# Cross-attention tail and third-block Q/K projection: evacuations split between ScalarE and VectorE, per-tile x2 transposes, K projected before Q

A Trainium2 kernel in raw Bass, reviewed for correctness before it was run.

## The reference

~~~python
import numpy as np
import jax
import jax.numpy as jnp
def _softmax(x, axis=-1):
    return jax.nn.softmax(x, axis=axis)
def _gelu(x):
    return jax.nn.gelu(x, approximate=True)
def _silu(x):
    return jax.nn.silu(x)
def _sigmoid(x):
    return jax.nn.sigmoid(x)
def _layernorm(x, axis=-1, eps=1e-05):
    m = jnp.mean(x, axis=axis, keepdims=True)
    v = jnp.var(x, axis=axis, keepdims=True)
    return (x - m) / jnp.sqrt(v + eps)
def _scatter_add(tgt, idx, src, axis=0):
    return tgt.at[idx].add(src)
def _segment_sum(src, seg, n):
    return jax.ops.segment_sum(src, seg, n)
kernel_name = 'mk_decoder_postln_d1_seqx_r4_bfa84f'
def setup_inputs(seed: int=0):
    np.random.seed(seed)
    _w = jnp.asarray
    def _rec_inputs():
        import jax
        import jax.numpy as jnp
        _rk = jax.random.key(seed)
        x = -0.0002928 + 1 * jax.random.normal(jax.random.fold_in(_rk, 1), (8, 512, 256), jnp.float32)
        _lenS = 512 - jax.random.randint(jax.random.fold_in(_rk, 7), (8,), 0, max(1, 512 // 4) + 1, jnp.int32)
        _lenS2 = 512 - jax.random.randint(jax.random.fold_in(_rk, 8), (8,), 0, max(1, 512 // 4) + 1, jnp.int32)
        _ctx_1024P = jax.random.normal(jax.random.fold_in(_rk, 11), (8, 16, 256), jnp.float32)
        _ctx_1024c = jax.random.dirichlet(jax.random.fold_in(_rk, 511), 0.3 * jnp.ones((16,), jnp.float32), (8, 512))
        _ctx_1024t = jnp.einsum('bsk,bkd->bsd', _ctx_1024c, _ctx_1024P)
        _ctx_1024t = _ctx_1024t * jax.lax.rsqrt(jnp.mean(jnp.square(_ctx_1024t)) + 1e-12) * 0.953939
        ctx_1024 = -1.39393e-06 + 0.999914 * (_ctx_1024t + 0.3 * jax.random.normal(jax.random.fold_in(_rk, 611), (8, 512, 256), jnp.float32))
        return (x, ctx_1024)
    x, ctx_1024 = _rec_inputs()
    def _L0_attn_setup():
        import jax, jax.numpy as jnp
        import numpy as np
        DECAY = 0.99
        LR = 0.01
        def _reference_tuple_inner(x, Wk, bk, Wv, bv, Wq, bq, Wo, bo):
            B, S, D = x.shape
            M = Wk.shape[0]
            k = jnp.einsum('bsd,md->bsm', x, Wk) + bk
            v = jnp.einsum('bsd,md->bsm', x, Wv) + bv
            q = jnp.einsum('bsd,md->bsm', x, Wq) + bq
            def step(state, kvq):
                k_t, v_t, q_t = kvq
                out_t = jnp.einsum('bij,bj->bi', state, q_t)
                state = DECAY * state + LR * jnp.einsum('bi,bj->bij', v_t, k_t)
                return (state, out_t)
            state0 = jnp.zeros((B, M, M), x.dtype)
            xs = (jnp.swapaxes(k, 0, 1), jnp.swapaxes(v, 0, 1), jnp.swapaxes(q, 0, 1))
            state, outs = jax.lax.scan(step, state0, xs)
            outs = jnp.swapaxes(outs, 0, 1)
            y = jnp.einsum('bsm,dm->bsd', outs, Wo) + bo
            return (y, state)
        key = jax.random.key(seed)
        ks = jax.random.split(key, 6)
        B, S, D, M = (4, 1024, 256, 128)
        sD = 1.0 / np.sqrt(D)
        sM = 1.0 / np.sqrt(M)
        return {'x': jax.random.normal(ks[0], (B, S, D), dtype=jnp.float32), 'Wk': jax.random.uniform(ks[1], (M, D), jnp.float32, -sD, sD), 'bk': jnp.zeros((M,), jnp.float32), 'Wv': jax.random.uniform(ks[2], (M, D), jnp.float32, -sD, sD), 'bv': jnp.zeros((M,), jnp.float32), 'Wq': jax.random.uniform(ks[3], (M, D), jnp.float32, -sD, sD), 'bq': jnp.zeros((M,), jnp.float32), 'Wo': jax.random.uniform(ks[4], (D, M), jnp.float32, -sM, sM), 'bo': jnp.zeros((D,), jnp.float32)}
    _L0_attn_all = _L0_attn_setup()
    _L0_attn_in = {k: v for k, v in _L0_attn_all.items() if k in ('Wk', 'bk', 'Wv', 'bv', 'Wq', 'bq', 'Wo', 'bo')}
    del _L0_attn_all
    def _L0_xattn_setup():
        import jax, jax.numpy as jnp
        import numpy as np
        D_MODEL = 256
        N_HEADS = 16
        D_K = D_MODEL // N_HEADS
        key = jax.random.key(seed)
        ks = jax.random.split(key, 11)
        B, S = (2, 512)
        scale = 0.02
        inp = {'q': jax.random.normal(ks[0], (B, S, D_MODEL), jnp.float32), 'k': jax.random.normal(ks[1], (B, S, D_MODEL), jnp.float32), 'v': jax.random.normal(ks[2], (B, S, D_MODEL), jnp.float32), 'w_q': jax.random.normal(ks[3], (D_MODEL, D_MODEL), jnp.float32) * scale, 'b_q': jnp.zeros((D_MODEL,), jnp.float32), 'w_k': jax.random.normal(ks[4], (D_MODEL, D_MODEL), jnp.float32) * scale, 'b_k': jnp.zeros((D_MODEL,), jnp.float32), 'w_v': jax.random.normal(ks[5], (D_MODEL, D_MODEL), jnp.float32) * scale, 'b_v': jnp.zeros((D_MODEL,), jnp.float32), 'w_o': jax.random.normal(ks[6], (D_MODEL, D_MODEL), jnp.float32) * scale, 'b_o': jnp.zeros((D_MODEL,), jnp.float32)}
        return inp
    _L0_xattn_all = _L0_xattn_setup()
    _L0_xattn_in = {k: v for k, v in _L0_xattn_all.items() if k in ('w_q', 'b_q', 'w_k', 'b_k', 'w_v', 'b_v', 'w_o', 'b_o')}
    del _L0_xattn_all
    def _L0_ffn_setup():
        import jax, jax.numpy as jnp
        import numpy as np
        NUM_HEADS = 16
        TOP_K = 2
        key = jax.random.key(seed)
        ks = jax.random.split(key, 5)
        B, S, D, E = (4, 512, 256, 8)
        scale = 0.02
        return {'x': jax.random.normal(ks[0], (B, S, D), dtype=jnp.float32), 'W_qkv': jax.random.normal(ks[1], (D, 3 * D), dtype=jnp.float32) * scale, 'b_qkv': jnp.zeros((3 * D,), dtype=jnp.float32), 'W_gate': jax.random.normal(ks[2], (D, E), dtype=jnp.float32) * scale, 'b_gate': jnp.zeros((E,), dtype=jnp.float32), 'W_experts': jax.random.normal(ks[3], (E, D, D), dtype=jnp.float32) * scale, 'b_experts': jnp.zeros((E, D), dtype=jnp.float32)}
    _L0_ffn_all = _L0_ffn_setup()
    _L0_ffn_in = {k: v for k, v in _L0_ffn_all.items() if k in ('W_qkv', 'b_qkv', 'W_gate', 'b_gate', 'W_experts', 'b_experts')}
    del _L0_ffn_all
    return {'x': x, 'ctx_1024': ctx_1024, 'L0_attn_Wk': _L0_attn_in['Wk'], 'L0_attn_bk': _L0_attn_in['bk'], 'L0_attn_Wv': _L0_attn_in['Wv'], 'L0_attn_bv': _L0_attn_in['bv'], 'L0_attn_Wq': _L0_attn_in['Wq'], 'L0_attn_bq': _L0_attn_in['bq'], 'L0_attn_Wo': _L0_attn_in['Wo'], 'L0_attn_bo': _L0_attn_in['bo'], 'L0_xattn_w_q': _L0_xattn_in['w_q'], 'L0_xattn_b_q': _L0_xattn_in['b_q'], 'L0_xattn_w_k': _L0_xattn_in['w_k'], 'L0_xattn_b_k': _L0_xattn_in['b_k'], 'L0_xattn_w_v': _L0_xattn_in['w_v'], 'L0_xattn_b_v': _L0_xattn_in['b_v'], 'L0_xattn_w_o': _L0_xattn_in['w_o'], 'L0_xattn_b_o': _L0_xattn_in['b_o'], 'L0_ffn_W_qkv': _L0_ffn_in['W_qkv'], 'L0_ffn_b_qkv': _L0_ffn_in['b_qkv'], 'L0_ffn_W_gate': _L0_ffn_in['W_gate'], 'L0_ffn_b_gate': _L0_ffn_in['b_gate'], 'L0_ffn_W_experts': _L0_ffn_in['W_experts'], 'L0_ffn_b_experts': _L0_ffn_in['b_experts']}
def reference(x, ctx_1024, L0_attn_Wk, L0_attn_bk, L0_attn_Wv, L0_attn_bv, L0_attn_Wq, L0_attn_bq, L0_attn_Wo, L0_attn_bo, L0_xattn_w_q, L0_xattn_b_q, L0_xattn_w_k, L0_xattn_b_k, L0_xattn_w_v, L0_xattn_b_v, L0_xattn_w_o, L0_xattn_b_o, L0_ffn_W_qkv, L0_ffn_b_qkv, L0_ffn_W_gate, L0_ffn_b_gate, L0_ffn_W_experts, L0_ffn_b_experts):
    import jax
    import jax.numpy as jnp
    def _L0_attn_ref(x, Wk, bk, Wv, bv, Wq, bq, Wo, bo):
        import jax, jax.numpy as jnp
        import numpy as np
        DECAY = 0.99
        LR = 0.01
        def _reference_tuple_inner(x, Wk, bk, Wv, bv, Wq, bq, Wo, bo):
            B, S, D = x.shape
            M = Wk.shape[0]
            k = jnp.einsum('bsd,md->bsm', x, Wk) + bk
            v = jnp.einsum('bsd,md->bsm', x, Wv) + bv
            q = jnp.einsum('bsd,md->bsm', x, Wq) + bq
            def step(state, kvq):
                k_t, v_t, q_t = kvq
                out_t = jnp.einsum('bij,bj->bi', state, q_t)
                state = DECAY * state + LR * jnp.einsum('bi,bj->bij', v_t, k_t)
                return (state, out_t)
            state0 = jnp.zeros((B, M, M), x.dtype)
            xs = (jnp.swapaxes(k, 0, 1), jnp.swapaxes(v, 0, 1), jnp.swapaxes(q, 0, 1))
            state, outs = jax.lax.scan(step, state0, xs)
            outs = jnp.swapaxes(outs, 0, 1)
            y = jnp.einsum('bsm,dm->bsd', outs, Wo) + bo
            return (y, state)
        return _reference_tuple_inner(x, Wk, bk, Wv, bv, Wq, bq, Wo, bo)[0]
    def _L0_xattn_ref(q, k, v, w_q, b_q, w_k, b_k, w_v, b_v, w_o, b_o):
        import jax, jax.numpy as jnp
        import numpy as np
        D_MODEL = 256
        N_HEADS = 16
        D_K = D_MODEL // N_HEADS
        B, S, _ = q.shape
        def proj(x, w, b):
            return (x @ w.T + b).reshape(B, S, N_HEADS, D_K).transpose(0, 2, 1, 3)
        qh = proj(q, w_q, b_q)
        kh = proj(k, w_k, b_k)
        vh = proj(v, w_v, b_v)
        scores = jnp.einsum('bhqd,bhkd->bhqk', qh, kh) / jnp.sqrt(jnp.asarray(D_K, jnp.float32))
        attn = jax.nn.softmax(scores, axis=-1)
        out = jnp.einsum('bhqk,bhkd->bhqd', attn, vh)
        out = out.transpose(0, 2, 1, 3).reshape(B, S, D_MODEL)
        return out @ w_o.T + b_o
    def _L0_ffn_ref(x, W_qkv, b_qkv, W_gate, b_gate, W_experts, b_experts):
        import jax, jax.numpy as jnp
        import numpy as np
        NUM_HEADS = 16
        TOP_K = 2
        B, S, D = x.shape
        H = NUM_HEADS
        hd = D // H
        E = W_gate.shape[-1]
        qkv = (x @ W_qkv + b_qkv).reshape(B, S, 3, H, hd)
        q, k, v = (qkv[:, :, 0], qkv[:, :, 1], qkv[:, :, 2])
        attn = jnp.einsum('bqhd,bkhd->bhqk', q, k) / jnp.sqrt(jnp.asarray(hd, x.dtype))
        attn = jax.nn.softmax(attn, axis=-1)
        attn_out = jnp.einsum('bhqk,bkhd->bqhd', attn, v).reshape(B, S, D)
        gate = jax.nn.softmax(x @ W_gate + b_gate, axis=-1)
        top_g, top_i = jax.lax.top_k(gate, TOP_K)
        combine = jnp.sum(jax.nn.one_hot(top_i, E, dtype=x.dtype) * top_g[..., None], axis=2)
        expert_out = jnp.einsum('bsd,edf->bsef', x, W_experts) + b_experts
        moe_out = jnp.einsum('bsef,bse->bsf', expert_out, combine)
        return attn_out + moe_out
    x = _layernorm(x + _L0_attn_ref(x, L0_attn_Wk, L0_attn_bk, L0_attn_Wv, L0_attn_bv, L0_attn_Wq, L0_attn_bq, L0_attn_Wo, L0_attn_bo), axis=-1)
    x = _layernorm(x + _L0_xattn_ref(x, ctx_1024, ctx_1024, L0_xattn_w_q, L0_xattn_b_q, L0_xattn_w_k, L0_xattn_b_k, L0_xattn_w_v, L0_xattn_b_v, L0_xattn_w_o, L0_xattn_b_o), axis=-1)
    x = _layernorm(x + _L0_ffn_ref(x, L0_ffn_W_qkv, L0_ffn_b_qkv, L0_ffn_W_gate, L0_ffn_b_gate, L0_ffn_W_experts, L0_ffn_b_experts), axis=-1)
    return x
_drawn_inputs = setup_inputs
def setup_inputs(seed=0):
    import zlib
    import numpy as np
    out = dict(_drawn_inputs(seed))
    spreads = {'L0_attn_bk': (0.0, 0.1),
     'L0_attn_bv': (0.0, 0.1),
     'L0_attn_bq': (0.0, 0.359),
     'L0_attn_bo': (0.0, 0.1),
     'L0_xattn_b_q': (0.0, 0.8),
     'L0_xattn_b_k': (0.0, 0.8),
     'L0_xattn_b_v': (0.0, 0.1),
     'L0_xattn_b_o': (0.0, 0.1),
     'L0_ffn_b_qkv': (0.0, 0.1),
     'L0_ffn_b_gate': (0.0, 0.1),
     'L0_ffn_b_experts': (0.0, 0.327)}
    factors = {'L0_xattn_w_q': 8.0, 'L0_xattn_w_k': 8.0}
    for name, (base, spread) in spreads.items():
        noise = np.random.default_rng([zlib.crc32(name.encode()), seed]).standard_normal(out[name].shape)
        drawn = base * np.exp(spread * noise) if base else spread * noise
        out[name] = jnp.asarray(drawn.astype(out[name].dtype))
    for name, factor in factors.items():
        out[name] = (out[name] * factor).astype(out[name].dtype)
    return out
~~~

## The kernel before

This version passed the check below.

Parts that the change does not touch are left out, as marked.

~~~python
from contextlib import ExitStack
import concourse.bass as bass
from concourse import mybir
F32 = mybir.dt.float32
BF16 = mybir.dt.bfloat16
I32 = mybir.dt.int32
F32R = mybir.dt.float32r
ALU = mybir.AluOpType
ACT = mybir.ActivationFunctionType
AX_X = mybir.AxisListType.X
P = 128
B, T, D = 8, 512, 256
DC = D // P
TB = T // P
MEM = 128
H, HD = 16, 16
G, HG = 4, 4
E = 8
TERMS = 6
ROWS = TERMS * HD
SHIFT = 2
Q_PART = (0, 0, 1, 0, 2, 1)
K_PART = (0, 1, 0, 2, 0, 1)
EPS = 1e-5
DECAY, RATE = 0.99, 0.01
LAYERS = 2
STEPS = G * TB
MAXES = H * TB
AHEAD = (32, 24)
RESUME = (3, 0)
PER_STEP = (5, 4)
NEXT_STEP = 5
SHIFT_AFTER = {(0, 1): 6, (0, 2): 9}
NEXT_FROM = 10
MOE_TILES = TB * E // 2
MOE_LEAD = 3
MOE_EARLY = 12
MOE_BANK = [3, 5, 0, 1, 2, 4] * 2 + [4] * (MOE_TILES - MOE_EARLY)
BESIDE = ({2: "q1", 3: "k1", 4: "v1", 5: "s0", 6: "s1", 7: "s23", 8: "o1", 9: "y01", 10: "y23", 14: "x0", 15: "x1"},
          {0: "kc0", 1: "qc0", 2: 12, 3: "kc1", 4: "qc1", 5: 13, 7: 14, 9: 15})
NORM_AT = 11
# ... lines 42 to 81 left out
RING = {more: ring_places(more) for more in (False, True)}
RING_FIRST = {tile: n - len(first_tiles(0, 0)) for n, tile in enumerate(first_tiles(1, 0))}
RING_N = len(RING[True])
RING_LEAD = len(first_tiles(0, 0))
SPLIT = 2.0 ** 12 + 1
class Signal:
    def __init__(self, ctx, nc, name, per_batch, unit=1, start=0):
        self.sem = ctx.enter_context(nc.semaphore(name))
# ... lines 90 to 94 left out
def decoder(nc, x, xT, ctxT, w, out):
    with ExitStack() as ctx:
        def sb(name, shape, dt=F32):
            return ctx.enter_context(nc.sbuf_tensor(name, shape, dt))
        def sig(name, per_batch, unit=1, start=0):
            return Signal(ctx, nc, name, per_batch, unit, start)
        W = {name: sb("w_" + name, list(ap.shape)) for name, ap in w.items() if name != "we"}
# ... lines 102 to 110 left out
        A_AT = [0, 512, 896, 1152]
# ... lines 112 to 158 left out
        sc = ctx.enter_context(nc.psum_tensor("sc", [P, 4, 512], F32))
        mx = ctx.enter_context(nc.psum_tensor("mx", [P, 2, 512], F32))
        op = ctx.enter_context(nc.psum_tensor("op", [P, 512], F32))
        ms = ctx.enter_context(nc.psum_tensor("ms", [P, 512], F32))
# ... lines 163 to 166 left out
        const = sig("const", 0)
        fills = sig("fills", 0)
        x_in = sig("x_in", 1, 16)
        xT_in = sig("xT_in", 1, 16)
        ctx_in = sig("ctx_in", 1, 16)
        y_out = sig("y_out", 1, 16)
        y_free = sig("y_free", 1, start=1)
        stack_in = [sig(f"stack_in{c}", LAYERS * 2 * TERMS, 16, start=1) for c in range(DC)]
        shift_in = sig("shift_in", LAYERS * G, 16)
        proj1 = sig("proj1", 3)
        projc = sig("projc", 4)
        lin_s = sig("lin_s", 3)
        lin_o = sig("lin_o", 1)
        lin_y = sig("lin_y", 2)
        x1t = sig("x1t", DC)
        x2t = sig("x2t", DC)
        projq = sig("projq", DC)
        ring = sig("ring", RING_N)
        score = sig("score", LAYERS * STEPS * 2, start=1)
        pv = sig("pv", LAYERS * STEPS, start=1)
        ht = sig("ht", DC)
        cross_y = sig("cross_y", 2)
        proj3 = sig("proj3", 2 * DC)
        proj3v = sig("proj3v", 2)
        gate = sig("gate", 1)
        cT = sig("cT", 1)
        moe_b = sig("moe_b", 2)
        moe_t = sig("moe_t", MOE_TILES)
        qk1_out = sig("qk1_out", 2)
        kc_out = sig("kc_out", 2 * DC)
        o1_out = sig("o1_out", 1)
        x1t_out = sig("x1t_out", DC)
        x2t_out = sig("x2t_out", DC)
        qc_out = sig("qc_out", 2 * DC)
        exp_out = sig("exp_out", LAYERS * STEPS * 2, start=1)
        oT_out = sig("oT_out", LAYERS * G, start=1)
        ht_out = sig("ht_out", DC)
        qk3_out = sig("qk3_out", 4 * DC)
        g_exp = sig("g_exp", 1)
        cT_out = sig("cT_out", 1)
# ... lines 207 to 212 left out
        ln_step = [sig(f"ln_step{k}", 4 + 4 + 3 + 9) for k in range(3)]
        ln_out = [sig(f"ln_out{k}", TB) for k in range(3)]
        q_step = sig("q_step", 2 * DC * 3)
        k_step = sig("k_step", 2 * DC * 3)
# ... lines 217 to 225 left out
        EARLY = ("wq1", "wk1", "wv1", "bq1", "bk1", "bv1", "wo1", "bo1", "decay", "ident")
        LATE = tuple(n for n in w if n not in EARLY)
# ... lines 228 to 235 left out
        def _(sp):
# ... lines 237 to 288 left out
            for name in LATE:
                sp.dma_start(we_all[:] if name == "we" else W[name][:], w[name]).then_inc(w_late.sem, 16)
            for c in range(DC):
                stack(0, 0, c)
# ... lines 293 to 297 left out
        def _(pe):
            def mm(dst, lhsT, rhs, first, last):
                return nc.tensor.matmul(dst, lhsT, rhs, start=first, stop=last, skip_group_check=True)
            def project(dst, wt, src, cols):
                for c in range(DC):
                    last = mm(dst, wt[:, c, cols], src[:, c, :], c == 0, c == DC - 1)
# ... lines 304 to 314 left out
            def spare(task, n):
# ... lines 316 to 324 left out
                elif task in ("s0", "s1", "s23"):
# ... lines 326 to 330 left out
                    for i in map(int, task[1:]):
                        last = mm(ms[:, at:at + T - i * P], k1T[:, i * P:i * P + P], q1T[:, i * P:T], True, True)
                        at += T - i * P
                    last.then_inc(lin_s.sem, 1)
                elif task == "o1":
                    pe.wait_ge(a1_out.sem, a1_out.after(n, 3))
                    for i in range(TB):
                        last = mm(ms[:, i * P:T], v1[:, i, :], a1[:, A_AT[i]:A_AT[i] + T - i * P], i == 0, i == TB - 1)
                    last.then_inc(lin_o.sem, 1)
                elif task in ("y01", "y23"):
                    if task == "y01":
# ... lines 342 to 344 left out
                    for j, t in enumerate(map(int, task[1:])):
                        last = mm(ms[:, j * D:j * D + D], o1T[:, t * P:t * P + P], W["wo1"][:], True, True)
                    last.then_inc(lin_y.sem, 1)
                elif task in ("x0", "x1"):
                    c = int(task[1])
                    if c == 0:
                        pe.wait_ge(ln_out[0].sem, ln_out[0].after(n, TB))
                    else:
                        pe.wait_ge(x1t_out.sem, x1t_out.after(n, 1))
# ... lines 354 to 361 left out
            def cross_v(n, half):
                pe.wait_ge(ctx_in.sem, ctx_in.after(n, 1))
                project_rows(V2_BANK[half], D, ctxT_s, W["wv2"], slice(0, D), (2 * half, 2 * half + 1)) \
                    .then_inc(projc.sem, 1)
            def ring_tile(b, tile, more, e=None):
                kind, elt, layer, n = tile
                at = ring_at(tile, more)
# ... lines 369 to 381 left out
                else:
                    pe.wait_ge(oT_out.sem, oT_out.after(e, layer * G + n + 1))
                    for t in range(TB):
                        last = nc.tensor.transpose(bank[:, t * P:t * P + P], oT[:, t * P:t * P + P], ident[:])
                last.then_inc(ring.sem, 1)
            def scores(b, layer, s, pair):
                g, kb = s // TB, s % TB
# ... lines 389 to 392 left out
                for j in range(2):
                    h = HG * g + 2 * pair + j
                    last = mm(sc[:, 2 * pair + j, :], ks[0:ROWS + SHIFT, h, kb * P:kb * P + P],
                              qs[0:ROWS + SHIFT, h, :], True, True)
                last.then_inc(score.sem, 1)
            def values(b, layer, s):
                g, kb = s // TB, s % TB
# ... lines 400 to 402 left out
                for j in range(HG):
                    last = mm(op[32 * j:32 * j + 32, :], v2[layer][:, kb, HG * g + j, :], probs[:, s % 2, j, :],
                              kb == 0, kb == TB - 1)
                last.then_inc(pv.sem, 1)
            def mixture(b, n):
                t, pair = n // (E // 2), n % (E // 2)
# ... lines 409 to 416 left out
                else:
                    pe.wait_ge(qk3_out.sem, qk3_out.after(b, {3: 4, 5: 6, 0: 8}[MOE_BANK[n]]))
                for k, (i, j) in enumerate(((0, 0), (1, 0), (0, 1))):
                    for c in range(DC):
                        last = mm(bank, x2T_part[i][:, c, t * P:t * P + P].bitcast(F32R),
                                  we_part[j][:, c, 2 * pair * D:2 * pair * D + 2 * D].bitcast(F32R),
                                  k == 0 and c == 0, k == 2 and c == DC - 1)
                last.then_inc(moe_t.sem, 1)
            def steps(b, layer, more):
                for s in range(STEPS):
# ... lines 427 to 441 left out
                    if isinstance(task, int):
                        if more and task == 12:
                            pe.wait_ge(qc_out.sem, qc_out.after(b + 1, 2))
                        if more and task == 13:
                            pe.wait_ge(qc_out.sem, qc_out.after(b + 1, 4))
                        mixture(b, task)
# ... lines 448 to 459 left out
            def turn(b, more):
                pe.wait_ge(exp_out.sem, exp_out.after(b, 0))
                steps(b, 0, more)
                pe.wait_ge(exp_out.sem, exp_out.after(b, STEPS * 2))
                pe.wait_ge(ring_out.sem, ring_out.after(b, ring_at(("heads", 0, 0, G - 1), more) + 1))
                for c in range(DC):
                    transpose_rows(sc[:, c, :], heads, c).then_inc(ht.sem, 1)
                pe.wait_ge(ht_out.sem, ht_out.after(b, DC))
                for h in range(2):
                    project_rows(sc[:, 2 + h, :], D, headsT, W["wo2"], slice(0, D), (2 * h, 2 * h + 1)).then_inc(cross_y.sem, 1)
                if more:
                    pe.wait_ge(x1t_out.sem, x1t_out.after(b + 1, DC))
                    cross_v(b + 1, 0)
                    pe.wait_ge(oT_out.sem, oT_out.after(b, G))
                    cross_v(b + 1, 1)
                pe.wait_ge(ln_out[1].sem, ln_out[1].after(b, TB))
                for c in range(DC):
                    transpose_rows(sc[:, c, :], x2, c).then_inc(x2t.sem, 1)
                pe.wait_ge(x2t_out.sem, x2t_out.after(b, DC))
                if more:
                    pe.wait_ge(vc_out.sem, vc_out.after(b + 1, 2))
                else:
                    pe.wait_ge(oT_out.sem, oT_out.after(b, G))
                w3 = W["wqkv3"]
                for n, bank in enumerate(QK3_BANK):
                    c, k = n // 2, n % 2
                    project(bank, w3, x2T, slice(k * D + c * P, k * D + c * P + P)).then_inc(proj3.sem, 1)
                    if n == 1:
                        project_rows(ms, E, x2T, W["wg"], slice(0, E), range(TB)).then_inc(gate.sem, 1)
                pe.wait_ge(qk3_out.sem, qk3_out.after(b, 2))
                for h in range(2):
                    project_rows(sc[:, 1 + h, :], D, x2T, w3, slice(2 * D, 3 * D), (2 * h, 2 * h + 1)).then_inc(proj3v.sem, 1)
                pe.wait_ge(x_cut.sem, x_cut.after(b, 3))
                for n in range(MOE_LEAD):
                    mixture(b, n)
                tiles = first_tiles(0, 1)
                ring_tile(b, tiles[0], more)
                pe.wait_ge(g_step.sem, g_step.after(b, 12))
                for t in range(TB):
                    last = nc.tensor.transpose(ms[:, t * P:t * P + P], comb[:, t, :], ident[:])
                last.then_inc(cT.sem, 1)
                for tile in tiles[1:3]:
                    ring_tile(b, tile, more)
                pe.wait_ge(cT_out.sem, cT_out.after(b, 1))
                for h in range(2):
                    if h == 1:
                        pe.wait_ge(moe_b_out.sem, moe_b_out.after(b, 1))
                    for j in range(2):
                        t = 2 * h + j
                        last = mm(ms[:, j * D:j * D + D], combT[:, t * P:t * P + P], W["be"][:], True, True)
                    last.then_inc(moe_b.sem, 1)
                    if h == 0:
                        for tile in tiles[3:5]:
                            ring_tile(b, tile, more)
                done = MOE_LEAD
                for n, tile in enumerate(tiles[5:]):
                    ring_tile(b, tile, more)
                    if n % 2 == 0 and done < MOE_EARLY:
                        mixture(b, done)
                        done += 1
                while done < MOE_EARLY:
                    mixture(b, done)
                    done += 1
# ... lines 523 to 548 left out
        def _(act):
            def copy(dst, src, bias=None, scale=1.0):
                if bias is None:
                    return nc.scalar.activation(dst, src, ACT.Copy)
                return nc.scalar.activation(dst, src, ACT.Identity, bias=bias, scale=scale)
            def cut(name, c, bank, bias, scale, done):
                copy(part_f[name][:, c, :], bank, bias[:, c:c + 1], scale).then_inc(done.sem, 1)
                copy(part[name][:, c, 0, :], bank, bias[:, c:c + 1], scale).then_inc(done.sem, 1)
            def spare(task, n):
                if task in ("q1", "k1"):
                    act.wait_ge(proj1.sem, proj1.after(n, 1 + (task == "k1")))
                    dst, bias = (q1T, "bq1") if task == "q1" else (k1T, "bk1")
                    copy(dst[:], ms[:], W[bias][:, 0:1]).then_inc(qk1_out.sem, 1)
                elif task == "o1":
                    act.wait_ge(lin_o.sem, lin_o.after(n, 1))
                    copy(o1T[:], ms[:]).then_inc(o1_out.sem, 1)
                elif task in ("x0", "x1"):
                    c = int(task[1])
                    act.wait_ge(x1t.sem, x1t.after(n, c + 1))
                    copy(x1T[:, c, :], ms[:]).then_inc(x1t_out.sem, 1)
                elif task in ("kc0", "kc1", "qc0", "qc1"):
                    c = int(task[2])
                    act.wait_ge(stack_in[c].sem, stack_in[c].after(n, 0))
                    if task[0] == "k":
                        act.wait_ge(projc.sem, projc.after(n, 2 + c + 1))
                        cut("k", c, ms[:], W["bk2"], 1.0, kc_out)
                    else:
                        act.wait_ge(projq.sem, projq.after(n, c + 1))
                        cut("q", c, ms[:], bq2, HD ** -0.5, qc_out)
            def exps(b, layer, s, pair):
                act.wait_ge(score.sem, score.after(b, (layer * STEPS + s) * 2 + pair + 1))
                if pair == 0:
                    act.wait_ge(pv.sem, pv.after(b, layer * STEPS + max(s - 1, 0)))
                nc.scalar.activation(probs[:, s % 2, 2 * pair:2 * pair + 2, :], sc[:, 2 * pair:2 * pair + 2, :],
                                     ACT.Exp).then_inc(exp_out.sem, 1)
            def group_out(b, layer, g, more):
                act.wait_ge(pv.sem, pv.after(b, layer * STEPS + TB * g + TB))
                if g >= 1:
                    act.wait_ge(ring.sem, ring.after(b, ring_at(("heads", 0, layer, g - 1), more) + 1))
                copy(oT[:], op[:]).then_inc(oT_out.sem, 1)
            def mixture(b, n):
                t, pair = n // (E // 2), n % (E // 2)
                bank = ms[:] if MOE_BANK[n] == 4 else op[:] if MOE_BANK[n] == 5 else sc[:, MOE_BANK[n], :]
                act.wait_ge(moe_t.sem, moe_t.after(b, n + 1))
                act.wait_ge(acc.sem, acc.after(b, 2 + 2 * max(n - 3, 0)))
                for j in range(2):
                    e = 2 * pair + j
                    nc.scalar.activation(moe[:, n % 4, j * D:j * D + D], bank[:, j * D:j * D + D], ACT.Copy,
                                         scale=comb[:, t, e:e + 1]).then_inc(moe_out.sem, 1)
            def steps(b, layer, more):
                for s in range(STEPS + 1):
                    if s < STEPS:
                        exps(b, layer, s, 0)
                    task = beside(layer, s - 1, more)
                    if isinstance(task, int):
                        mixture(b, task)
                    elif task:
                        spare(task, b + 1)
                    if s < STEPS:
                        exps(b, layer, s, 1)
                    if s % TB == 0 and s >= 1:
                        group_out(b, layer, s // TB - 1, more)
            def turn(b, more):
                steps(b, 0, more)
                for c in range(DC):
                    act.wait_ge(ht.sem, ht.after(b, c + 1))
                    copy(headsT[:, c, :], sc[:, c, :]).then_inc(ht_out.sem, 1)
                for c in range(DC):
                    act.wait_ge(x2t.sem, x2t.after(b, c + 1))
                    copy(x2T[:, c, :], sc[:, c, :]).then_inc(x2t_out.sem, 1)
                for n, bank in enumerate(QK3_BANK):
                    c = n // 2
                    act.wait_ge(stack_in[c].sem, stack_in[c].after(b, 2 * TERMS))
                    act.wait_ge(proj3.sem, proj3.after(b, n + 1))
                    if n % 2 == 0:
                        cut("q", c, bank, bq3, HD ** -0.5, qk3_out)
                    else:
                        cut("k", c, bank, W["bk3"], 1.0, qk3_out)
                    if n == 1:
                        act.wait_ge(g_step.sem, g_step.after(b, 3))
                        nc.scalar.activation(g_e[:], g_l[:], ACT.Exp).then_inc(g_exp.sem, 1)
                act.wait_ge(cT.sem, cT.after(b, 1))
                copy(combT[:], ms[:]).then_inc(cT_out.sem, 1)
                for h in range(2):
                    act.wait_ge(moe_b.sem, moe_b.after(b, h + 1))
                    act.wait_ge(acc.sem, acc.after(b, 0))
                    copy(moe[:, h, :], ms[:]).then_inc(moe_b_out.sem, 1)
                for n in range(MOE_EARLY):
                    mixture(b, n)
                steps(b, 1, more)
            for signal in (exp_out, moe_out, oT_out):
                signal.prime(act)
            for name in EARLY:
                if name not in ("wq1", "wk1", "ident"):
                    act.dma_start(W[name][:], w[name]).then_inc(w_in.sem, 16)
            act.wait_ge(w_in.sem, 16 * len(EARLY))
            nc.scalar.copy(identb[:], ident[:]).then_inc(const.sem, 1)
            for task in BESIDE[0].values():
                spare(task, 0)
            act.wait_ge(w_late.sem, 16 * len(LATE))
            nc.scalar.mul(bq2[:], W["bq2"][:], HD ** -0.5).then_inc(const.sem, 1)
            nc.scalar.mul(bq3[:], W["bq3"][:], HD ** -0.5).then_inc(const.sem, 1)
            act.wait_ge(const.sem, 3)
            for task in BESIDE[1].values():
                if not isinstance(task, int):
                    spare(task, 0)
            with act.Fori(0, B - 1) as b:
                turn(b, True)
            turn(B - 1, False)
        @block.vector
        def _(dve):
            def spare(task, n):
# ... lines 661 to 665 left out
                elif task in ("s0", "s1", "s23"):
                    dve.wait_ge(lin_s.sem, lin_s.after(n, ("s0", "s1", "s23").index(task) + 1))
                    at = 0
                    for i in map(int, task[1:]):
                        wide = T - i * P
                        last = nc.vector.tensor_tensor(a1[:, A_AT[i]:A_AT[i] + wide], ms[:, at:at + wide],
                                                       W["decay"][:, 0:wide], ALU.mult)
                        at += wide
                    last.then_inc(a1_out.sem, 1)
                elif task in ("y01", "y23"):
                    h = int(task == "y23")
# ... lines 677 to 680 left out
                elif task in ("qc0", "qc1"):
                    cut(n, 0, int(task[2]), qc_out)
            def values_in(n, dst, bank, h, bias, signal, done):
                dve.wait_ge(signal.sem, signal.after(n, done))
                return nc.vector.tensor_tensor(
                    dst[:, 2 * h:2 * h + 2, :, 0:HD], bank.rearrange("p (n h d) -> p n h d", n=2, h=H),
                    bias[:].rearrange("p (o h d) -> p o h d", o=1, h=H).broadcast_to([P, 2, H, HD]), ALU.add)
            def cross_v(n):
                for h in range(2):
                    values_in(n, v2[0], V2_BANK[h], h, W["bv2"], projc, h + 1).then_inc(vc_out.sem, 1)
            def high(dst, rest, src, signal, at):
                nc.vector.scalar_tensor_tensor(out=rest[:], in0=src[:], scalar=SPLIT, in1=src[:],
                                               op0=ALU.mult, op1=ALU.subtract).then_inc(signal.sem, 1)
                dve.wait_ge(signal.sem, at)
                nc.vector.scalar_tensor_tensor(out=dst[:].bitcast(F32R), in0=src[:], scalar=SPLIT, in1=rest[:],
                                               op0=ALU.mult, op1=ALU.subtract).then_inc(signal.sem, 1)
            def layer_norm(k, n, dst):
                step = ln_step[k]
                for t in range(TB):
                    dve.wait_ge(res_out[k].sem, res_out[k].after(n, t // 2 + 1))
                    nc.vector.bn_stats(stats[:, t, :], res[:, t, :]).then_inc(step.sem, 1)
                for t in range(TB):
                    dve.wait_ge(step.sem, step.after(n, t + 1))
                    stand(dve, "dve")
                    nc.vector.bn_aggr(mv[:, t, :], stats[:, t, :]).then_inc(step.sem, 1)
                dve.wait_ge(step.sem, step.after(n, 8))
                nc.vector.tensor_scalar(var[:], mv[:, :, 1], EPS, None, ALU.add).then_inc(step.sem, 1)
                dve.wait_ge(step.sem, step.after(n, 9))
                nc.vector.tensor_scalar(seed[:], var[:].bitcast(I32), 1, None, ALU.logical_shift_right) \
                    .then_inc(step.sem, 1)
                dve.wait_ge(step.sem, step.after(n, 10))
                nc.vector.tensor_scalar(rstd_i[:], seed[:], -1.0, float(0x5F3759DF), ALU.mult, ALU.add) \
                    .then_inc(step.sem, 1)
                guess = rstd_i[:].bitcast(F32)
                for i in range(3):
                    m = 11 + 3 * i
                    dve.wait_ge(step.sem, step.after(n, m))
                    nc.vector.scalar_tensor_tensor(out=newton[:, 0, :], in0=guess, scalar=-0.5, in1=guess,
                                                   op0=ALU.mult, op1=ALU.mult).then_inc(step.sem, 1)
                    dve.wait_ge(step.sem, step.after(n, m + 1))
                    nc.vector.tensor_tensor(newton[:, 1, :], newton[:, 0, :], var[:], ALU.mult).then_inc(step.sem, 1)
                    dve.wait_ge(step.sem, step.after(n, m + 2))
                    nc.vector.scalar_tensor_tensor(out=rstd[:, i, :], in0=newton[:, 1, :], scalar=1.5, in1=guess,
                                                   op0=ALU.add, op1=ALU.mult).then_inc(step.sem, 1)
                    guess = rstd[:, i, :]
                dve.wait_ge(step.sem, step.after(n, 20))
                for t in range(TB):
                    nc.vector.tensor_scalar(dst[:, t, :], res[:, t, :], mv[:, t, 0:1], rstd[:, 2, t:t + 1],
                                            ALU.subtract, ALU.mult).then_inc(ln_out[k].sem, 1)
            def cut(n, layer, c, done):
                m = (layer * DC + c) * 3
                dve.wait_ge(done.sem, done.after(n, (2 if layer == 0 else 4) * c + 2))
                if m:
                    dve.wait_ge(q_step.sem, q_step.after(n, m))
                nc.vector.tensor_tensor(part_r["q"][:], part_f["q"][:, c, :], part["q"][:, c, 0, :], ALU.subtract) \
                    .then_inc(q_step.sem, 1)
                dve.wait_ge(q_step.sem, q_step.after(n, m + 1))
                nc.vector.tensor_copy(part["q"][:, c, 1, :], part_r["q"][:]).then_inc(q_step.sem, 1)
                dve.wait_ge(q_step.sem, q_step.after(n, m + 2))
                nc.vector.tensor_tensor(part["q"][:, c, 2, :], part_r["q"][:], part["q"][:, c, 1, :], ALU.subtract) \
                    .then_inc(q_step.sem, 1)
            def ring_tile(b, tile, more, e=None):
                kind, elt, layer, n = tile
                at = ring_at(tile, more)
                e = b + elt if e is None else e
                bank = mx[:, at % 2, :]
                dve.wait_ge(ring.sem, ring.after(b, at + 1))
                if kind == "max":
                    nc.vector.tensor_reduce(maxes[:, n:n + 1], bank, AX_X, ALU.max).then_inc(ring_out.sem, 1)
                    g, size = n // (HG * TB), HG * TB
                    if n % size == size - 1:
                        m = maxes[:, g * size:(g + 1) * size]
                        dve.wait_ge(ring_out.sem, ring_out.after(b, at + 1))
                        nc.vector.tensor_scalar(shift_n[:, g, 0:size], m, -1.0, None, ALU.mult).then_inc(shift_cut.sem, 1)
                        dve.wait_ge(shift_cut.sem, shift_cut.after(e, (layer * G + g) * SHIFT + 1))
                        nc.vector.scalar_tensor_tensor(out=shift_n[:, g, size:2 * size], in0=m, scalar=-1.0,
                                                       in1=shift_n[:, g, 0:size], op0=ALU.mult,
                                                       op1=ALU.subtract).then_inc(shift_cut.sem, 1)
                elif kind == "shift":
                    nc.vector.tensor_copy(shift_r[:, n, :], bank[0:SHIFT * HG * TB, 0:P // 2].bitcast(BF16)) \
                        .then_inc(ring_out.sem, 1)
                else:
                    v = bank.rearrange("p (n h d) -> p n h d", n=TB, h=HG)
                    nc.vector.reciprocal(rsum[:, n % 2], v[:, :, :, HD]).then_inc(rs.sem, 1)
                    dve.wait_ge(rs.sem, rs.after(b, layer * G + n + 1))
                    dst = heads[:, :, n * HG * HD:(n + 1) * HG * HD].rearrange("p n (h d) -> p n h d", h=HG)
                    nc.vector.tensor_tensor(dst, v[:, :, :, 0:HD],
                                            rsum[:, n % 2].rearrange("p n (h o) -> p n h o", o=1).broadcast_to([P, TB, HG, HD]),
                                            ALU.mult).then_inc(ring_out.sem, 1)
# ... lines 770 to 809 left out
                nc.vector.tensor_tensor(tied[:], other, mine, ALU.is_equal).then_inc(g_step.sem, 1)
                g_wait(b, 8)
                earlier = W["earlier"][:].rearrange("p (o m) -> p o m", o=1).broadcast_to([P, TB, E * E])
                nc.vector.tensor_tensor(tied[:].rearrange("p n e m -> p n (e m)"),
                                        tied[:].rearrange("p n e m -> p n (e m)"), earlier, ALU.mult) \
                    .then_inc(g_step.sem, 1)
                g_wait(b, 9)
                nc.vector.tensor_tensor(above[:], above[:], tied[:], ALU.add).then_inc(g_step.sem, 1)
                g_wait(b, 10)
                nc.vector.tensor_reduce(rank[:], above[:], AX_X, ALU.add).then_inc(g_step.sem, 1)
                g_wait(b, 11)
                nc.vector.scalar_tensor_tensor(out=comb[:, :, 0:E], in0=rank[:], scalar=2.0, in1=g_p[:],
                                               op0=ALU.is_lt, op1=ALU.mult).then_inc(g_step.sem, 1)
            def turn(b, more):
                steps(b, 0, more)
                dve.wait_ge(x1b_out.sem, x1b_out.after(b, 1))
                if more:
                    dve.wait_ge(ln_out[0].sem, ln_out[0].after(b + 1, TB))
                for h in range(2):
                    dve.wait_ge(cross_y.sem, cross_y.after(b, h + 1))
                    nc.vector.tensor_tensor(res[:, 2 * h:2 * h + 2, :], sc[:, 2 + h, :].rearrange("p (n d) -> p n d", n=2),
                                            x1b[:, 2 * h:2 * h + 2, :], ALU.add).then_inc(res_out[1].sem, 1)
                layer_norm(1, b, x2)
                if more:
                    cross_v(b + 1)
                dve.wait_ge(x2t_out.sem, x2t_out.after(b, DC))
                high(x2T_part[0], x_rest, x2T, x_cut, x_cut.after(b, 1))
                cut(b, 1, 0, qk3_out)
                combine(b)
                for h in range(2):
                    values_in(b, v2[1], sc[:, 1 + h, :], h, W["bv3"], proj3v, h + 1).then_inc(v3_out.sem, 1)
                cut(b, 1, 1, qk3_out)
                for tile in first_tiles(0, 1):
                    ring_tile(b, tile, more)
                steps(b, 1, more)
                dve.wait_ge(acc.sem, acc.after(b, 2 + 2 * MOE_TILES))
                dve.wait_ge(ring_out.sem, ring_out.after(b, ring_at(("heads", 0, 1, G - 1), more) + 1))
                for h in range(2):
                    nc.vector.tensor_tensor(res[:, 2 * h:2 * h + 2, :], heads[:, 2 * h:2 * h + 2, :],
                                            x2[:, 2 * h:2 * h + 2, :], ALU.add).then_inc(res_out[2].sem, 1)
                dve.wait_ge(y_free.sem, y_free.after(b, 0))
                layer_norm(2, b, y)
            for n in range(LAYERS):
                nc.vector.memset(v2[n][:, :, :, HD:32], 1.0).then_inc(fills.sem, 1)
# ... lines 854 to 856 left out
            for task in BESIDE[0].values():
                spare(task, 0)
                if task == "y23":
                    layer_norm(0, 0, x1)
            dve.wait_ge(w_late.sem, 16 * len(LATE))
            high(we_part[0], w_rest, we_all, w_cut, 1)
# ... lines 863 to 867 left out
            for tile in first_tiles(1, 0):
                ring_tile(0, tile, None, e=0)
            with dve.Fori(0, B - 1) as b:
                turn(b, True)
            turn(B - 1, False)
        @block.gpsimd
        def _(pool):
            def input_bias(n):
                pool.wait_ge(x_in.sem, x_in.after(n, 1))
                nc.gpsimd.tensor_tensor(x_s[:], x_s[:],
                                        W["bo1"][:].rearrange("p (o d) -> p o d", o=1).broadcast_to([P, TB, D]),
                                        ALU.add).then_inc(xb_out.sem, 1)
            def cut(n, layer, c, done, at):
                m = (layer * DC + c) * 3
                pool.wait_ge(done.sem, done.after(n, at))
                if m:
                    pool.wait_ge(k_step.sem, k_step.after(n, m))
# ... lines 885 to 887 left out
                stand(pool, "pool")
                nc.gpsimd.tensor_copy(part["k"][:, c, 1, :], part_r["k"][:]).then_inc(k_step.sem, 1)
                pool.wait_ge(k_step.sem, k_step.after(n, m + 2))
                nc.gpsimd.tensor_tensor(part["k"][:, c, 2, :], part_r["k"][:], part["k"][:, c, 1, :], ALU.subtract) \
                    .then_inc(k_step.sem, 1)
            def turn(b, more):
                pool.wait_ge(ln_out[0].sem, ln_out[0].after(b, TB))
                nc.gpsimd.tensor_tensor(x1b[:], x1[:],
                                        W["bo2"][:].rearrange("p (o d) -> p o d", o=1).broadcast_to([P, TB, D]),
                                        ALU.add).then_inc(x1b_out.sem, 1)
                if more:
                    input_bias(b + 1)
                pool.wait_ge(x_cut.sem, x_cut.after(b, 2))
                nc.gpsimd.tensor_tensor(x2T_part[1][:].bitcast(F32R), x2T[:], x2T_part[0][:], ALU.subtract).then_inc(x_cut.sem, 1)
                for c in range(DC):
                    cut(b, 1, c, qk3_out, 4 * c + 4)
                for h in range(2):
                    pool.wait_ge(moe_b_out.sem, moe_b_out.after(b, h + 1))
                    nc.gpsimd.tensor_tensor(x2[:, 2 * h:2 * h + 2, :], x2[:, 2 * h:2 * h + 2, :],
                                            moe[:, h, :].rearrange("p (n d) -> p n d", n=2), ALU.add).then_inc(acc.sem, 1)
                for n in range(MOE_TILES):
                    t = n // (E // 2)
                    for j in range(2):
                        pool.wait_ge(moe_out.sem, moe_out.after(b, 2 * n + j + 1))
                        pool.wait_ge(acc.sem, acc.after(b, 2 + 2 * n + j))
                        nc.gpsimd.tensor_tensor(x2[:, t, :], x2[:, t, :], moe[:, n % 4, j * D:j * D + D], ALU.add) \
                            .then_inc(acc.sem, 1)
                    if more and n in (MOE_EARLY - 1, MOE_EARLY):
                        c = n - (MOE_EARLY - 1)
                        cut(b + 1, 0, c, kc_out, 2 * c + 2)
                pool.wait_ge(ln_out[2].sem, ln_out[2].after(b, TB))
                stand(pool, "pool")
                nc.gpsimd.dma_start(out[bass.ds(b, 1)].rearrange("o (n p) d -> p (o n) d", p=P), y[:]) \
# ... lines 921 to 927 left out
            for c in range(DC):
                cut(0, 0, c, kc_out, 2 * c + 2)
            pool.wait_ge(w_late.sem, 16 * len(LATE))
            pool.wait_ge(w_cut.sem, 2)
# ... lines 932 to 939 left out
def kernel(**inputs):
# ... lines 941 to 973 left out
    ap = {n: nc.dram_tensor(n, a.shape, F32, kind="ExternalInput").ap() for n, a in arrays.items()}
    out = nc.dram_tensor("out_0", x.shape, F32, kind="ExternalOutput").ap()
# ... lines 976 to 979 left out
~~~

## The change

The change shortens the serial stretch between cross-attention and the third block. ScalarE and VectorE each evacuate one of the two transposed banks, for `headsT` and for `x2T`. PE starts transposing `x2` as each normalised tile appears, and the residual add is interleaved with `bn_stats`. K is projected and cut before Q so that the slower GpSimd cut starts earlier, with the `qk3_out` counts moved to match.

~~~diff
--- before.py
+++ after.py
@@ -178,9 +178,9 @@
         lin_s = sig("lin_s", 3)
         lin_o = sig("lin_o", 1)
         lin_y = sig("lin_y", 2)
         x1t = sig("x1t", DC)
-        x2t = sig("x2t", DC)
+        x2t = sig("x2t", 1)
         projq = sig("projq", DC)
         ring = sig("ring", RING_N)
         score = sig("score", LAYERS * STEPS * 2, start=1)
         pv = sig("pv", LAYERS * STEPS, start=1)
@@ -471,19 +471,21 @@
                     pe.wait_ge(x1t_out.sem, x1t_out.after(b + 1, DC))
                     cross_v(b + 1, 0)
                     pe.wait_ge(oT_out.sem, oT_out.after(b, G))
                     cross_v(b + 1, 1)
-                pe.wait_ge(ln_out[1].sem, ln_out[1].after(b, TB))
-                for c in range(DC):
-                    transpose_rows(sc[:, c, :], x2, c).then_inc(x2t.sem, 1)
+                for t in range(TB):
+                    pe.wait_ge(ln_out[1].sem, ln_out[1].after(b, t + 1))
+                    for c in range(DC):
+                        last = nc.tensor.transpose(sc[:, c, t * P:(t + 1) * P], x2[:, t, c * P:(c + 1) * P], ident[:])
+                last.then_inc(x2t.sem, 1)
                 pe.wait_ge(x2t_out.sem, x2t_out.after(b, DC))
                 if more:
                     pe.wait_ge(vc_out.sem, vc_out.after(b + 1, 2))
                 else:
                     pe.wait_ge(oT_out.sem, oT_out.after(b, G))
                 w3 = W["wqkv3"]
                 for n, bank in enumerate(QK3_BANK):
-                    c, k = n // 2, n % 2
+                    c, k = n // 2, 1 - n % 2
                     project(bank, w3, x2T, slice(k * D + c * P, k * D + c * P + P)).then_inc(proj3.sem, 1)
                     if n == 1:
                         project_rows(ms, E, x2T, W["wg"], slice(0, E), range(TB)).then_inc(gate.sem, 1)
                 pe.wait_ge(qk3_out.sem, qk3_out.after(b, 2))
@@ -609,19 +611,17 @@
                     if s % TB == 0 and s >= 1:
                         group_out(b, layer, s // TB - 1, more)
             def turn(b, more):
                 steps(b, 0, more)
-                for c in range(DC):
-                    act.wait_ge(ht.sem, ht.after(b, c + 1))
-                    copy(headsT[:, c, :], sc[:, c, :]).then_inc(ht_out.sem, 1)
-                for c in range(DC):
-                    act.wait_ge(x2t.sem, x2t.after(b, c + 1))
-                    copy(x2T[:, c, :], sc[:, c, :]).then_inc(x2t_out.sem, 1)
+                act.wait_ge(ht.sem, ht.after(b, 1))
+                copy(headsT[:, 0, :], sc[:, 0, :]).then_inc(ht_out.sem, 1)
+                act.wait_ge(x2t.sem, x2t.after(b, 1))
+                copy(x2T[:, 0, :], sc[:, 0, :]).then_inc(x2t_out.sem, 1)
                 for n, bank in enumerate(QK3_BANK):
                     c = n // 2
                     act.wait_ge(stack_in[c].sem, stack_in[c].after(b, 2 * TERMS))
                     act.wait_ge(proj3.sem, proj3.after(b, n + 1))
-                    if n % 2 == 0:
+                    if n % 2 == 1:
                         cut("q", c, bank, bq3, HD ** -0.5, qk3_out)
                     else:
                         cut("k", c, bank, W["bk3"], 1.0, qk3_out)
                     if n == 1:
@@ -693,11 +693,13 @@
                                                op0=ALU.mult, op1=ALU.subtract).then_inc(signal.sem, 1)
                 dve.wait_ge(signal.sem, at)
                 nc.vector.scalar_tensor_tensor(out=dst[:].bitcast(F32R), in0=src[:], scalar=SPLIT, in1=rest[:],
                                                op0=ALU.mult, op1=ALU.subtract).then_inc(signal.sem, 1)
-            def layer_norm(k, n, dst):
+            def layer_norm(k, n, dst, residual=None):
                 step = ln_step[k]
                 for t in range(TB):
+                    if residual and t % 2 == 0:
+                        residual(t // 2)
                     dve.wait_ge(res_out[k].sem, res_out[k].after(n, t // 2 + 1))
                     nc.vector.bn_stats(stats[:, t, :], res[:, t, :]).then_inc(step.sem, 1)
                 for t in range(TB):
                     dve.wait_ge(step.sem, step.after(n, t + 1))
@@ -728,9 +730,9 @@
                     nc.vector.tensor_scalar(dst[:, t, :], res[:, t, :], mv[:, t, 0:1], rstd[:, 2, t:t + 1],
                                             ALU.subtract, ALU.mult).then_inc(ln_out[k].sem, 1)
             def cut(n, layer, c, done):
                 m = (layer * DC + c) * 3
-                dve.wait_ge(done.sem, done.after(n, (2 if layer == 0 else 4) * c + 2))
+                dve.wait_ge(done.sem, done.after(n, 2 * c + 2 if layer == 0 else 4 * c + 4))
                 if m:
                     dve.wait_ge(q_step.sem, q_step.after(n, m))
                 nc.vector.tensor_tensor(part_r["q"][:], part_f["q"][:, c, :], part["q"][:, c, 0, :], ALU.subtract) \
                     .then_inc(q_step.sem, 1)
@@ -821,16 +823,20 @@
                 nc.vector.scalar_tensor_tensor(out=comb[:, :, 0:E], in0=rank[:], scalar=2.0, in1=g_p[:],
                                                op0=ALU.is_lt, op1=ALU.mult).then_inc(g_step.sem, 1)
             def turn(b, more):
                 steps(b, 0, more)
+                dve.wait_ge(ht.sem, ht.after(b, 2))
+                nc.vector.tensor_copy(headsT[:, 1, :], sc[:, 1, :]).then_inc(ht_out.sem, 1)
                 dve.wait_ge(x1b_out.sem, x1b_out.after(b, 1))
                 if more:
                     dve.wait_ge(ln_out[0].sem, ln_out[0].after(b + 1, TB))
-                for h in range(2):
+                def cross_sum(h):
                     dve.wait_ge(cross_y.sem, cross_y.after(b, h + 1))
                     nc.vector.tensor_tensor(res[:, 2 * h:2 * h + 2, :], sc[:, 2 + h, :].rearrange("p (n d) -> p n d", n=2),
                                             x1b[:, 2 * h:2 * h + 2, :], ALU.add).then_inc(res_out[1].sem, 1)
-                layer_norm(1, b, x2)
+                layer_norm(1, b, x2, cross_sum)
+                dve.wait_ge(x2t.sem, x2t.after(b, 1))
+                nc.vector.tensor_copy(x2T[:, 1, :], sc[:, 1, :]).then_inc(x2t_out.sem, 1)
                 if more:
                     cross_v(b + 1)
                 dve.wait_ge(x2t_out.sem, x2t_out.after(b, DC))
                 high(x2T_part[0], x_rest, x2T, x_cut, x_cut.after(b, 1))
@@ -899,9 +905,9 @@
                     input_bias(b + 1)
                 pool.wait_ge(x_cut.sem, x_cut.after(b, 2))
                 nc.gpsimd.tensor_tensor(x2T_part[1][:].bitcast(F32R), x2T[:], x2T_part[0][:], ALU.subtract).then_inc(x_cut.sem, 1)
                 for c in range(DC):
-                    cut(b, 1, c, qk3_out, 4 * c + 4)
+                    cut(b, 1, c, qk3_out, 4 * c + 2)
                 for h in range(2):
                     pool.wait_ge(moe_b_out.sem, moe_b_out.after(b, h + 1))
                     nc.gpsimd.tensor_tensor(x2[:, 2 * h:2 * h + 2, :], x2[:, 2 * h:2 * h + 2, :],
                                             moe[:, h, :].rearrange("p (n d) -> p n d", n=2), ALU.add).then_inc(acc.sem, 1)
~~~

## The check

The check is the build for the chip, then a run in the instruction-level simulator with its race detector on. The run must end, and the outputs must be finite and agree with the reference within bounds. The ways it can end:

A. it passes
B. a data race: two accesses to the same memory (SBUF, PSUM or DRAM) that nothing orders, a PSUM bank conflict among them
C. a semaphore race: a wait that different increments can meet, or an increment or clear that is not ordered with a wait and can change what the wait sees
D. deadlock or hang: instructions wait on each other for ever, whether the build finds the cycle, the simulator stops, or the run times out
E. NaN or inf turns up in an output or on the way
F. wrong values: finite, but they differ from the reference by more than the check allows
G. a read of memory that was never written or still holds another tile's data, or an access out of bounds
H. the build refuses the kernel: no space, an operand or instruction that the hardware rules do not allow, or a check of the builder such as low-precision accumulation
I. the chip stops the program with an error

## The review, before the run

**`qk3_out` after the K/Q swap.** ScalarE adds two per `cut`, in order n=0..3. K c0 now ends at 2, Q c0 at 4, K c1 at 6 and Q c1 at 8. VectorE waits for `4 * c + 4`, giving 4 and 8; GpSimd waits for `4 * c + 2`, giving 2 and 6. Both match.

PE computes `k = 1 - n % 2`, so even n takes columns D..2D, which are K. ScalarE's even branch is now `cut("k", ...)` with `bk3`. Columns, bias and destination agree.

The waits that free banks (2 before `proj3v`, `{3: 4, 5: 6, 0: 8}` in `mixture`) follow n, not Q or K, so they still hold.

**Deadlock around the gate.** VectorE's `cut(b, 1, 0, qk3_out)` now needs count 4, and `combine(b)` follows it. At n == 1 ScalarE waits for `g_step` 3, which comes from `combine`. The Q cut is issued before that wait, so count 4 arrives and VectorE proceeds. PE does not block between n=0 and n=3. No cycle.

**`x2t` at one per batch.** PE increments on the last of eight transposes. ScalarE and VectorE both wait for `x2t.after(b, 1)`. PE cannot increment again before `x2t_out` reaches DC, so both waits have passed by then.

**`ht_out` and `x2t_out` with two incrementers.** Each engine adds one, and every visible wait asks for the full DC. Neither engine can add its next-batch increment before PE has passed the wait: the next `ht` and `x2t` come later in PE's stream. VectorE's own `x2t_out` wait is safe too, because the next `x2t` needs a later `ln_out[1]` from VectorE. Only the correct pair of increments can meet these waits.

**PSUM banks.**
- ScalarE reads `sc[:, 0]` and VectorE reads `sc[:, 1]`, which are different banks.
- PE may write the c=1 head transpose while ScalarE reads bank 0. This overlap existed before.
- The `x2` transposes follow PE's `ht_out` wait, so both head banks are empty.
- `cross_sum(h)` reads `sc[:, 2 + h]`. Both reads precede `ln_out[1]`, and the Q/K projections follow `x2t_out`.
- `proj3v` rewrites banks 1 and 2 after `x2t_out` and `qk3_out` 2.
- Alternating the transposes between two banks is harmless, because nothing accumulates.

**SBUF reuse.**
- `headsT[:, 1]` is the buffer of `x2T[:, 1]`: PE's previous reads precede this batch's `ht` in PE order, and PE has waited for the previous batch's `x_cut` 3, after VectorE's and GpSimd's reads, before it.
- `x2T[:, 1]`: GpSimd's previous read ends before `x_cut` 3, which PE waits for before the next `x2t`.
- `high` reads all of `x2T` after VectorE's wait for both increments.
- `x2[:, t, :]` is written by VectorE with one `ln_out[1]` increment per tile. PE waits for `t + 1` before reading that tile.

**Layer norm with the residual.** At t=0 and t=2 `residual(t // 2)` adds one to `res_out[1]`. The next line waits for `t // 2 + 1`, so `bn_stats` never runs ahead. The 20 `ln_step` increments per call are unchanged, and the other two layer norms pass no residual.

**VectorE arriving at `ht`.** VectorE used to wait for `cross_y` here, which lies beyond `ht` with only `ht_out` between. Its preceding `steps` cannot depend on anything PE does after `ht`, because PE waits for `ring_out` of their last `heads` tile before `ht`.

**Numerics and shapes.** The copies are [128, 512] with unchanged operands. Products, splits and sums are the same.

**Least trust.** The SP `stack` function is not shown. It moves parts of Q and K into `qs` and `ks`. If its part-0 transfer for Q waited directly for `qk3_out` at `4c+2`, it would now read `part["q"]` while ScalarE writes it. Waits on `q_step` and `k_step` are safe, since a cut's first step already follows the right `qk3_out` count. Both visible cut consumers were updated, which suggests that no stale count remains.

A 0.81, B 0.07, C 0.04, D 0.03, E 0.01, F 0.02, G 0.01, H 0.01, I 0.00

Forecast: A.

## The result

The version passed the check.

## Which parts matter

Each of these was run through the same check:

- the change without its part at lines 475 to 485 (from `pe.wait_ge(ln_out[1].sem, ln_out[1].after(b, TB))`) of the kernel before: failed with a data race ("PsumBankConflict: PSUM bank conflict (core 0): DVE READ(sc) and the earlier PE WRITE(sc) both use PSUM bank 1, partitions 0-31, and nothing orders them: the earlier instruction is PE instruction #324 and engine DVE is only synchronized with PE instructions through #320. Two engines may not access one 2048-byte PSUM bank within the same 32-partition quadrant at the same time, reads included and whether or not their bytes overlap (here partitions 0-127 on PE and 0-127 on DVE): the bank is one single-ported RAM per partition and the hardware does not arbitr")
- the change without its part at lines 613 to 623 (from `for c in range(DC):`) of the kernel before: failed with a data race ("PsumBankConflict: PSUM bank conflict (core 0): Activation READ(sc) and the earlier DVE READ(sc) both use PSUM bank 1, partitions 0-31, and nothing orders them: the earlier instruction is DVE instruction #161 and engine Activation is only synchronized with DVE instructions through #160. Two engines may not access one 2048-byte PSUM bank within the same 32-partition quadrant at the same time, reads included and whether or not their bytes overlap (here partitions 0-127 on DVE and 0-127 on Activation): the bank is one single-ported RAM per partition and the ")

## Why

The change moves one bank's evacuation from ScalarE to VectorE, twice, and swaps the order of Q and K. It holds because writer, waiters and counts were changed together.

**`x2t` and the transposed `x2` banks.** PE now alternates between `sc[:, 0, ...]` and `sc[:, 1, ...]` inside the `t` loop. `last` is the c=1 transpose of the last row tile, and it alone carries `last.then_inc(x2t.sem, 1)`. The declaration is `x2t = sig("x2t", 1)`, and both readers wait for `x2t.after(b, 1)`. By then PE has finished both banks.

The first ablation shows what this carries. With the old PE hunk, `x2t` rises after c=0 and again after c=1, while VectorE still waits for one increment per batch. The check stopped on DVE READ(sc) against PE WRITE(sc) in bank 1: DVE was synchronized with PE only through #320, and the PE write was #324. That fits a VectorE copy of `sc[:, 1, :]` released by the c=0 increment. The same hunk also restores `k = n % 2`, which would put Q columns into ScalarE's K cut. The run stopped before that could show.

**One evacuator per bank.** ScalarE copies `sc[:, 0, :]` and VectorE copies `sc[:, 1, :]`, for both `headsT` and `x2T`. The second ablation restores ScalarE's loops over both banks. Activation and DVE then both read bank 1, and the check refused it although both are reads. The rule is in the tool text, and the Trainium skill's "PSUM — Partial Sum Buffer" says the same. The message does not name the pair. The restored `x2t.after(b, c + 1)` asks at c=1 for a second increment in a batch that now has one, which points to the heads pair. That hunk also restores the even/odd Q and K branches, and with VectorE's copies gives three increments per batch on `ht_out`; the check stopped at the bank conflict instead.

**`ht_out` and `x2t_out` with two producers.** Each batch gets one increment from ScalarE and one from VectorE. The visible consumers wait for `DC`, so they need both. The next batch's `ht` and `x2t` come later in PE's stream than PE's waits, and the next `x2t` also needs a later `ln_out[1]` from VectorE, which covers VectorE's own `x2t_out` wait. So neither engine can supply both increments.

**`qk3_out` after the swap.** ScalarE adds two per cut, in the order K0, Q0, K1, Q1, which end at 2, 4, 6 and 8. VectorE's Q cut waits for `4 * c + 4` (4, 8) and GpSimd's K cut for `4 * c + 2` (2, 6). Had VectorE kept the old counts 2 and 6, it could have read `part_f["q"]` before ScalarE wrote it. Not run.

**Gate order.** In ScalarE's stream the Q cut at n == 1 precedes the wait for `g_step` 3. In VectorE's stream `cut(b, 1, 0, qk3_out)` precedes `combine(b)`. VectorE's wait for 4 is met by a cut ScalarE issues before it blocks, so there is no cycle.

**Early reading of `x2`.** Each normalised tile adds one to `ln_out[1]`, and PE waits for `t + 1` before it transposes tile `t`.

**Residual inside the norm.** `residual(t // 2)` runs before the `res_out` wait that it satisfies. Called after that wait, it would leave VectorE waiting for its own later instruction. Not run.

The ablations cover the PE hunk and the ScalarE hunk only. The declaration, the norm, the VectorE copies and the two cut counts rest on reading and on the pass of the whole. SP's `stack` body is left out; the pass shows that it did not race here.

## On a chip

The pass says nothing of whether the split saves time on a chip; no timing is shown. For the bank rule, the Trainium skill's "PSUM — Partial Sum Buffer" states that the hardware does not arbitrate a collision, so a chip run depends on the same semaphore orderings the detector accepted. No chip run is shown.

## The review in hindsight

The forecast was right. The deciding step was tabulating `qk3_out` after the swap (2, 4, 6, 8) and matching it against `4 * c + 4` and `4 * c + 2`, then following ScalarE's n == 1 branch to see that the Q cut precedes the `g_step` wait.

The `x2t` paragraph noted that PE increments "on the last of eight transposes" and that both engines wait for one. The first ablation shows that this is load-bearing: with an increment after c=0, VectorE's copy of bank 1 loses its order with PE. The line "ScalarE reads `sc[:, 0]` and VectorE reads `sc[:, 1]`, which are different banks" is the other point an ablation confirmed, since two reads of bank 1 were refused.

The reserve of 0.07 for a race rested on the SP function that is left out. The pass closes it for this version.

## What to carry to other kernels

When the evacuation of several PSUM banks is split between two engines, check that each bank has one evacuator or that its evacuators are ordered, because two engines' unordered reads of one bank in the same 32-partition quadrant are refused just as a read against a write is. When a producer's increments are merged into one, check that the increment sits after the last write to every bank that any waiter reads, and that declaration and waits use the new count. The two half-made versions run here both stopped at a bank conflict; other half-made versions may fail differently.
